# A change to a kernel

A Trainium2 kernel in raw Bass. Each change is traced through the code before it is run; then its result is given, and at the end why.

## The inputs

From the reference program:

~~~python
kernel_name = 'mk_seq_postln_d2_jaxref_r4_8a5948'
~~~

The reference program's inputs, by name, type and shape:

~~~text
L0_attn_x: float32 [4, 1024, 256]
L0_attn_Wq: float32 [256, 256]
L0_attn_Wk: float32 [256, 256]
L0_attn_Wv: float32 [256, 512]
L0_attn_Wg: float32 [256, 512]
L0_attn_Wgk1: float32 [256, 16]
L0_attn_Wgk2: float32 [16, 256]
L0_attn_bgk2: float32 [256]
L0_attn_Wo: float32 [512, 256]
L0_attn_rms_w: float32 [128]
L0_ffn_ln_gamma: float32 [256]
L0_ffn_ln_beta: float32 [256]
L0_ffn_router_w: float32 [8, 256]
L0_ffn_gate_up_w: float32 [8, 1536, 256]
L0_ffn_down_w: float32 [8, 256, 768]
L0_ffn_shared_gate_up_w: float32 [512, 256]
L0_ffn_shared_down_w: float32 [256, 256]
L1_attn_Wq: float32 [512, 256]
L1_attn_bq: float32 [512]
L1_attn_Wk: float32 [512, 256]
L1_attn_bk: float32 [512]
L1_attn_Wv: float32 [256, 256]
L1_attn_bv: float32 [256]
L1_attn_Wo: float32 [256, 256]
L1_attn_bo: float32 [256]
L1_attn_head_norm_w: float32 [16, 16]
L1_attn_lq1: float32 [16, 16]
L1_attn_lk1: float32 [16, 16]
L1_attn_lq2: float32 [16, 16]
L1_attn_lk2: float32 [16, 16]
L1_ffn_Wr: float32 [256, 8]
L1_ffn_Wi: float32 [8, 256, 256]
L1_ffn_Wo: float32 [8, 256, 256]
~~~

## The kernel

This version passes the check below. Parts that the changes do not touch are left out, as marked.

~~~python
from collections import namedtuple
from contextlib import ExitStack
import numpy as np
import concourse.bass as bass
from concourse import mybir
F32 = mybir.dt.float32
BF16 = mybir.dt.bfloat16
F32R = mybir.dt.float32r
I32 = mybir.dt.int32
U32 = mybir.dt.uint32
NT = 71
ALU = mybir.AluOpType
ACT = mybir.ActivationFunctionType
AX = mybir.AxisListType.X
# ... lines 15 to 59 left out
def gla(nc, A, K, PS, D, own):
    ctx = ExitStack()
    S = GLA(K.banks[0])
# ... lines 63 to 73 left out
    GAM, BET, RW = sb("GAM", [128, 256]), sb("BET", [128, 256]), sb("RW", [128, 2, 32])
    SEL = sb("SEL", [128, 16])
    TRI, MSK = sb("TRI", [128, 128]), sb("MSK", [128, 128], I32)
    XTS = [sb(f"XTS{i}", [128, 2, 4, 128]) for i in range(2)]
    XS = [sb(f"XS{i}", [128, 4, 256]) for i in range(2)]
    NTT = sb("NTT", [128, 2, 4, 128])
    XG = sb("XG", [128, 512])
    GA, GE, GG = sb("GA", [128, 1024]), sb("GE", [128, 1024]), sb("GG", [128, 1024])
    EP, EM = sb("EP", [128, 2, 512]), sb("EM", [128, 2, 512])
    QG = sb("QG", [128, 2, 512])
    KD, KG = sb("KD", [128, 2, 512]), sb("KG", [128, 2, 512])
    KZ = sb("KZ", [128, 4, 256])
    V = sb("V", [128, 4, 512])
    AT = sb("AT", [128, 16, 128])
    SG = sb("SG", [128, 4, 512])
    Y, YT = sb("Y", [128, 4, 512]), sb("YT", [128, 16, 128])
    ST8 = sb("S", [128, 2, 2, 4, 128])
    SQ = sb("SQ", [128, 128])
    WIN = [sb(f"WIN{i}", [128, 1536]) for i in HALF]
    WPH = [sb(f"WPH{i}", [128, 1536], F16) for i in HALF]
    WPL = [w[:].bitcast(F16)[:, 0:1536] for w in WIN]
    SS, SL, SR = sb("SS", [128, 16]), sb("SL", [128, 16]), sb("SR", [128, 16])
    raw = {n: (Y if n in "qv" else YT)[:].rearrange("p a b -> p (a b)")[:, c:c + 2 * w].rearrange("p (k w) -> p k w", k=2)
           for n, c, w in (("q", 0, 256), ("k", 0, 256), ("v", 1024, 512), ("g", 1024, 512))}
    squares = [GA[:, 0:512], GA[:, 512:1024], GE[:, 0:512], GE[:, 512:1024]]
    finished = {0: 1, 2: 2, 1: 3, 3: 4}
    xt_ld, xs_ld, xs_st = (S.g_xt0, S.g_xt1), (S.g_xs0, S.g_xs1), (S.g_st0, S.g_st1)
    piece_ld, piece_st = (S.g_ws0, S.g_ws1), (S.g_wst0, S.g_wst1)
    nth = lambda t: 16 * (t // 2 + 1)
    scale_of = lambda n: 2 * (n // 3) + n % 3 if n % 3 < 2 else 16 + n // 3
    ctx.close()
    turned = [list(range(8))]
    for t in range(8):
        turned.append([turned[-1][r] for r in (1, 2, 6, 3, 4, 5, 7, 0)])
    def out_banks(t):
        places = ((7, 0, 5, 6), (5, 6), (5, 6)) if t < 8 else ((3, 4, 6, 7), (3, 4), (6, 7))
        return (*([turned[t][i] for i in p] for p in places), turned[t][5 if t < 8 else 3])
    def logit_bank(u):
        return turned[u + 2][0] if u < 6 else out_banks(u + 1)[3]
    def sp(e, side):
        for d, n in ((K.EPS, "c_eps"), (K.IDN, "c_idn"), (K.IREV, "c_irev"), (W1, "wgk1")):
            e.dma_start(d[:], A[n]).then_inc(S.g_ld_first, 16)
        e.dma_start(XTS[0][:].rearrange("p k b s -> p (k b) s"), A["xt"][0]).then_inc(S.g_xt0, 16)
        e.dma_start(W2[:], A["wgk2"]).then_inc(S.g_ld_first, 16)
        for n in "qkvg":
            e.dma_start(raw[n], A[f"w{n}0"]).then_inc(S.g_ld_w, 16)
        for d, n in ((TRI, "c_tri"), (MSK, "c_msk"), (RMS, "rms"), (WO, "wo0")):
            e.dma_start(d[:], A[n]).then_inc(S.g_ld_tri, 16)
        e.dma_start(XTS[1][:].rearrange("p k b s -> p (k b) s"), A["xt"][1]).then_inc(S.g_xt1, 16)
        for t in HALF:
            e.dma_start(XS[t][:], x_in[:, :, t, :]).then_inc(xs_ld[t], 16)
        for d, n in ((GAM, "gam"), (BET, "bet"), (RW, "rw"), (SEL, "c_sel")):
            e.dma_start(d[:], A[n]).then_inc(S.g_ld_out, 16)
        def weights(n):
            if n > 1:
                e.wait_ge(piece_st[n % 2], 32 * (n // 2))
            j = 1536 * (n % 3)
            e.dma_start(WIN[n % 2][:], A["we"][n // 3][:, j:j + 1536]).then_inc(piece_ld[n % 2], 16)
        def pairs(n):
            j = n % 3
            e.wait_ge(S.wplo, n + 1)
            for d, o in ((WPH, (0, 1536, 6144)[j]), (WPL, (3072, 4608, 7680)[j])):
                e.dma_start(D.WP[n // 3][:, o:o + 1536], d[n % 2][:, 0:1536]).then_inc(piece_st[n % 2], 16)
        weights(0)
        weights(1)
        e.wait_ge(S.g_ld_out, 64)
        for d, n in ((D.XR[0:128, :], 256), (D.XN[0:128, 0:256], 256), (D.XN[0:128, 256:260], 4)):
            e.dma_start(d, GAM[:, 0:n]).then_inc(S.g_nst, 16)
        for t in range(9):
            if t == 8:
                side.ahead_experts(e)
            if t > 0:
                pairs(3 * t - 1)
            if t < 6:
                e.wait_ge(S.xlo, t + 1)
                e.wait_ge(S.pe_x1, t + 1)
                e.dma_start(XTS[t % 2][:].rearrange("p k b s -> p (k b) s"), A["xt"][t + 2]).then_inc(xt_ld[t % 2], 16)
            if t < 8:
# ... lines 152 to 159 stand in the diff
                u = t - 1
                e.wait_ge(S.mv, 2 * u + 2)
                e.dma_start(x_out[:, :, u, :], XS[u % 2][:]).then_inc(xs_st[u % 2], 16)
            if t < 7:
                weights(3 * t + 3)
            if t > 0:
                if u + 2 < 8:
                    e.wait_ge(xs_st[u % 2], nth(u))
                    e.wait_ge(S.nr, u + 1)
                    e.dma_start(XS[u % 2][:], x_in[:, :, u + 2, :]).then_inc(xs_ld[u % 2], 16)
                e.wait_ge(S.nr, u + 1)
                e.dma_start(xn_out[:, :, u, :], nav[:, :, u, :]).then_inc(S.g_nst, 16)
    def pool(e):
        for d, z in ((AT, 0.0), (ST8, 0.0)):
            e.memset(d[:], z).then_inc(S.g_cleared, 1)
        for t in range(9):
            u = t - 1
            if t < 8:
                for h in HALF:
                    lastc = EP[:, h, :].rearrange("p (c s) -> p c s", s=64)[:, :, 63:64].to_broadcast([128, 8, 64])
                    e.wait_ge(S.kd, 2 * t + h + 1)
                    e.wait_ge(S.ep, 2 * t + h + 1)
                    if t > 0:
                        e.wait_ge(S.pe_kz, 2 * t)
                    e.tensor_tensor(KG[:, h, :].rearrange("p (c s) -> p c s", s=64), KD[:, h, :].rearrange("p (c s) -> p c s", s=64),
                                    lastc, ALU.mult).then_inc(S.kg, 1)
                if t == 0:
                    e.wait_ge(S.g_ld_tri, 64)
                    e.tensor_scalar(WO[:], WO[:], RMS[:, 0:1], None, ALU.mult).then_inc(S.wor, 1)
    def act(e, side):
        def explog():
            e.preload_act_table_set("natural_log_exp_and_others")
        def high(n):
            c, w, p = scale_of(n), WIN[n % 2], WPH[n % 2]
            e.wait_ge(piece_ld[n % 2], 16 * (n // 2 + 1))
            if n > 1:
                e.wait_ge(piece_st[n % 2], 32 * (n // 2))
            k = own.act.on(e.activation(p[:], w[:], ACT.Square, accum_out=K.WSS[:, c:c + 1]))
            e.wait_ge(own.act.sem, k)
            k = own.act.on(e.activation(K.WSC[:, c:c + 1], K.WSS[:, c:c + 1], ACT.Ln, bias=K.EPS[:, 3:4], scale=2.0 ** -30))
            e.wait_ge(own.act.sem, k)
            k = own.act.on(e.activation(K.WSC[:, c:c + 1], K.WSC[:, c:c + 1], ACT.Exp, scale=-0.5))
            e.wait_ge(own.act.sem, k)
            e.activation(p[:], w[:], ACT.Copy, scale=K.WSC[:, c:c + 1]).then_inc(S.wphi, 1)
        def turned_logits(u):
            e.wait_ge(S.pe_x1, u + 3)
            e.wait_ge(S.pe_lg, u)
            e.activation(XG[:, 256:512], PS[:, logit_bank(u), 256:512], ACT.Copy).then_inc(S.xg, 1)
        def gate_rows(t):
            e.wait_ge(S.pe_x1, t + 1)
            if t > 0:
                e.wait_ge(S.pe_g2, 2 * t)
            n = 512 if t > 1 else 256
            e.activation(XG[:, 0:n], PS[:, turned[t][0], 0:n], ACT.Identity, bias=K.EPS[:, 4:5], scale=1.0).then_inc(S.xg, 1)
        def roots(t, p):
            c = slice(8 * p, 8 * p + 8)
            e.wait_ge(S.sm, 4 * t + 2 * p + 2)
            rsqrt(e, own.act, K, SR[:, c], SS[:, c], SL[:, c], 1.0 / 128, 0).then_inc(S.sr, 1)
        for t in range(9):
            u = t - 1
            bank = turned[t]
            yt_bank = out_banks(t)[0]
            if t == 0:
                e.wait_ge(S.g_xt0, 16)
                e.activation(XTH[:], XTS[0][:], ACT.Copy).then_inc(S.xhi, 1)
                e.wait_ge(S.g_ld_w, 64)
                for n in "qkvg":
                    e.activation(WH[n][0][:], raw[n], ACT.Copy).then_inc(S.whi, 1)
            if t < 8:
                if t == 0:
                    gate_rows(0)
                explog()
                for p in HALF:
                    kb, c = bank[5 + p], slice(512 * p, 512 * p + 512)
                    e.wait_ge(S.pe_g2, 2 * t + p + 1)
# ... lines 235 to 293 left out
                rsqrt(e, own.act, K, K.RS[:, 0:4], K.MV[:, 0:4, 1], K.LV[:, 0:4], 1.0, 0).then_inc(S.rs, 1)
            if t < 8:
                if t < 7:
                    e.wait_ge(xt_ld[(t + 1) % 2], nth(t + 1))
                    e.wait_ge(S.pe_g, 4 * t + 4)
                    e.activation(XTH[:], XTS[(t + 1) % 2][:], ACT.Copy).then_inc(S.xhi, 1)
            if t == 8:
                side.silu(e, 1, 0)
                side.silu(e, 1, 1)
                turned_logits(7)
            if t < 8:
                high(3 * t + 2)
                if t == 0:
                    e.wait_ge(S.g_ld_out, 64)
                    for i, d in enumerate((GAM, BET)):
                        n = own.act.on(e.activation(GE[:, 256 * i:256 * i + 256], d[:], ACT.Square, accum_out=K.GBN[:, i:i + 1]))
                    e.wait_ge(own.act.sem, n)
                if t > 0:
                    for k in HALF:
                        e.wait_ge(S.pe_nt, 2 * u + k + 1)
                        if u > 0:
                            e.wait_ge(S.pe_x1, u + 2)
                        e.activation(NTT[:, k], rows(PS[:, out_banks(t)[2][k], :]), ACT.Copy).then_inc(S.ntt, 1)
                for b in QUAD:
                    e.wait_ge(S.pe_o, 8 * t + 4 + finished[b])
                    e.wait_ge(S.gg, 2 * t + 2)
                    if t == 7 and b == 3:
                        e.wait_ge(S.sm, 4 * t + 1)
                    e.activation(squares[0] if t == 7 and b == 3 else squares[b], PS[:, bank[(3, 4, 7, 0)[b]], :], ACT.Square).then_inc(S.sq, 1)
                    if b == 2:
                        roots(t, 0)
                if t == 7:
                    side.turned_x(e, 0)
                else:
                    gate_rows(t + 1)
                roots(t, 1)
    def dve(e, side):
        def low(n):
            c, w, h, l = scale_of(n), WIN[n % 2], WPH[n % 2], WPL[n % 2]
            e.wait_ge(S.wphi, n + 1)
            e.scalar_tensor_tensor(out=l, in0=w[:], scalar=K.WSC[:, c:c + 1], in1=h[:], op0=ALU.mult, op1=ALU.subtract).then_inc(S.wplo, 1)
        for t in range(9):
            u = t - 1
            bank = turned[t]
            _, wo_bank, nt_bank, lg_bank = out_banks(t)
            xu = [XS[u % 2][:, b, :] for b in QUAD]
            if t == 0:
                e.wait_ge(S.xhi, 1)
                e.tensor_tensor(XTL[:], XTS[0][:], XTH[:].bitcast(F32), ALU.subtract).then_inc(S.xlo, 1)
                for i, n in enumerate("qkvg"):
                    e.wait_ge(S.whi, i + 1)
                    e.tensor_tensor(WH[n][1][:], raw[n], WH[n][0][:].bitcast(F32), ALU.subtract).then_inc(S.wlo, 1)
            if t < 8:
                for p in HALF:
                    c = slice(512 * p, 512 * p + 512)
                    e.wait_ge(S.ga, 2 * t + p + 1)
                    if t > 0:
                        e.wait_ge(S.pe_tri, 2 * t)
                    e.scalar_tensor_tensor(out=GG[:, c], in0=PS[:, bank[5 + p], :], scalar=0.0, in1=GA[:, c],
                                           op0=ALU.min, op1=ALU.subtract).then_inc(S.gg, 1)
                for h in HALF:
                    e.wait_ge(S.ep, 2 * t + h + 1)
                    e.wait_ge(S.pe_qk, 4 * t + h + 1)
                    if t > 0:
                        e.wait_ge(S.pe_o, 8 * t)
                    e.scalar_tensor_tensor(out=QG[:, h, :], in0=PS[:, bank[1 + h], :], scalar=0.125, in1=EP[:, h, :],
                                           op0=ALU.mult, op1=ALU.mult).then_inc(S.qg, 1)
                    e.wait_ge(S.em, 2 * t + h + 1)
                    e.wait_ge(S.pe_qk, 4 * t + 2 + h + 1)
                    if t > 0:
                        e.wait_ge(S.pe_at, 4 * t)
                        e.wait_ge(S.kg, 2 * t)
                    e.tensor_tensor(KD[:, h, :], PS[:, bank[3 + h], :], EM[:, h, :], ALU.mult).then_inc(S.kd, 1)
            for p in HALF:
                if t > 0:
                    e.wait_ge(S.pe_wo, 2 * u + p + 1)
# ... lines 370 to 377 stand in the diff
            if t == 8:
                side.gate_up(e, 0, 1)
            if t < 8:
                for h in HALF:
                    for hh in HALF:
                        i = 2 * h + hh
                        e.wait_ge(S.pe_at, 4 * t + i + 1)
                        if t == 0:
                            e.wait_ge(S.g_cleared, 1)
                            e.wait_ge(S.g_ld_tri, 64)
                        else:
                            e.wait_ge(S.pe_ob, t)
                        for p in HALF:
# ... lines 391 to 402 stand in the diff
                e.wait_ge(S.rs, 2 * u + 2)
                if u == 0:
                    e.wait_ge(S.g_ld_out, 64)
                for b in QUAD:
                    n = own.dve.on(e.scalar_tensor_tensor(out=nav[:, b, u, :], in0=xu[b], scalar=K.MV[:, b, 0:1], in1=GAM[:], op0=ALU.subtract, op1=ALU.mult))
                for b in QUAD:
                    e.wait_ge(own.dve.sem, n - 3 + b)
                    a = e.scalar_tensor_tensor(out=nav[:, b, u, :], in0=nav[:, b, u, :], scalar=K.RS[:, b:b + 1], in1=BET[:], op0=ALU.mult, op1=ALU.add)
                a.then_inc(S.nr, 1)
            def bring_logits(u):
                e.wait_ge(S.pe_lg, u + 1)
                e.tensor_copy(lgv[:, :, u, :].rearrange("p (h j) e -> p h j e", h=2),
                              PS[:, logit_bank(u), 0:32].rearrange("p (j h e) -> p h j e", j=2, h=2)).then_inc(S.lg, 1)
            def gated(b):
                for hd in QUAD:
                    c = slice(128 * hd, 128 * hd + 128)
                    e.wait_ge(S.sr, 2 * t + b // 2 + 1)
                    e.wait_ge(S.sga, 4 * t + b + 1)
                    if t > 0:
                        e.wait_ge(S.pe_yt, 4 * t)
                    a = e.scalar_tensor_tensor(out=Y[:, b, c], in0=PS[:, bank[(3, 4, 7, 0)[b]], c],
                                               scalar=SR[:, 4 * b + hd:4 * b + hd + 1], in1=SG[:, b, c], op0=ALU.mult, op1=ALU.mult)
                a.then_inc(S.yy, 1)
            def turn_out():
                for k in HALF:
                    e.wait_ge(S.pe_nt, 2 * u + k + 1)
                    e.wait_ge(S.pe_lg, u)
                    e.tensor_copy(NTT[:, k], rows(PS[:, nt_bank[k], :])).then_inc(S.ntt, 1)
            if t < 8:
                for c in HALF:
                    for h in HALF:
                        for b in QUAD:
                            i = 16 * t + 8 * c + 4 * h + b
                            ecol = EP[:, h, 128 * b + 64 * c + 63:128 * b + 64 * c + 64]
                            e.wait_ge(S.pe_sk, 2 * t + h + 1)
                            if c == 1:
                                e.wait_ge(S.pe_o, 8 * t + 4)
                            if i >= 8:
                                e.wait_ge(S.ss, i - 7)
                            else:
                                e.wait_ge(S.g_cleared, 2)
                            e.scalar_tensor_tensor(out=ST8[:, 1 - c, h, b, :], in0=ST8[:, c, h, b, :], scalar=ecol,
                                                   in1=PS[:, bank[(5, 1)[c] + h], 128 * b:128 * b + 128], op0=ALU.mult, op1=ALU.add).then_inc(S.ss, 1)
                if t < 7:
                    e.wait_ge(S.xhi, t + 2)
                    e.tensor_tensor(XTL[:], XTS[(t + 1) % 2][:], XTH[:].bitcast(F32), ALU.subtract).then_inc(S.xlo, 1)
                for b in QUAD:
                    src = squares[0] if t == 7 and b == 3 else squares[b]
                    e.wait_ge(S.sq, 4 * t + b + 1)
                    if t > 0:
                        e.wait_ge(S.sr, 2 * t - 1 + b // 2)
                    e.tensor_reduce(SS[:, 4 * b:4 * b + 4], src.rearrange("p (h v) -> p h v", h=4), AX, ALU.add).then_inc(S.sm, 1)
                    if b == 2:
                        gated(0)
                        gated(1)
                gated(2)
                gated(3)
                if t > 0:
                    bring_logits(u)
                if t < 7:
                    low(3 * t + 2)
            else:
                side.gate_up(e, 1, 0)
                side.gate_up(e, 1, 1)
                turn_out()
            if t == 8:
                bring_logits(7)
            if t == 7:
                side.gate_up(e, 0, 0)
                low(23)
    def pe(e, side):
        idn = K.IDN
        def project(o, n, b, k, start, stop):
            return mm3(e, o, XTH[:, k, b, :], XTL[:, k, b, :], WH[n][0][:, k, :], WH[n][1][:, k, :], start, stop)
        def strips(o, w, x):
# ... lines 478 to 492 left out
        for t in range(9):
# ... lines 494 to 581 left out
            if t < 8:
                for h in HALF:
                    e.wait_ge(S.qg, 2 * t + 2)
                    e.wait_ge(S.kd, 2 * t + 2)
                    for b in QUAD:
                        c = slice(128 * b, 128 * b + 128)
                        for hh in HALF:
                            r = slice(64 * hh, 64 * hh + 64)
                            a = e.matmul(PS[:, bank[1 + 2 * h + hh], c], KD[r, h, c], QG[r, h, c], start=True, stop=True)
# ... lines 591 to 630 left out
            if t < 8:
                for h in HALF:
                    e.wait_ge(S.kz, 2 * t + 2)
                    e.wait_ge(S.sga, 4 * t + h + 3)
                    for b in QUAD:
                        for c in HALF:
                            r = slice(64 * c, 64 * c + 64)
                            for hh in HALF:
                                hd = 2 * h + hh
                                a = e.matmul(PS[64 * hh:64 * hh + 64, bank[(5, 1)[c] + h], 128 * b:128 * b + 128],
                                             KZ[r, b, 64 * hd:64 * hd + 64], V[r, b, 128 * hd:128 * hd + 128], start=True, stop=True)
                    a.then_inc(S.pe_sk, 1)
                for c in HALF:
                    if c == 1 and t > 0:
                        turn_out()
                    for f in HALF:
                        if f:
                            e.wait_ge(S.pe_of, 2 * (2 * t + c + 1))
                        for n in QUAD:
# ... lines 650 to 654 left out
                            for b, hh in ((j, f), (2 + j, 1 - f)):
                                hd, r = 2 * h + hh, slice(64 * hh, 64 * hh + 64)
# ... lines 657 to 685 left out
class Vector:
# ... lines 687 to 697 left out
    def red(self, o, x, op):
        self.wait()
        return self.put(self.e.tensor_reduce(o, x, AX, op))
# ... lines 701 to 723 left out
def turned_weights(sb):
    parts = [[sb(f"WW{n}{i}", [128, 2, 512], F32R) for i in HALF] for n in "HL"]
    tables = [sb(f"CS{i}", [128, 2, 1024], F32) for i in HALF]
    return namedtuple("Turned", "high low raw squares tables")(
        parts[0], parts[1], [tables[0][:, :, 512 * i:512 * i + 512] for i in HALF], [tables[1][:, :, 512 * i:512 * i + 512] for i in HALF], tables)
LARGEST = 2.0 ** 13
MOE = group("""m_ld_cnt m_ld_shared m_ld_we m_ld_first m_xr0 m_xr1 m_st0 m_st1 m_one m_gex
    pe_snt pe_sup pe_sdn pe_cnt pe_xt pe_up pe_ht pe_dn
    snt ssu shs sxa lgs probs chosen gap gexp te gex rev gat hot pe_ss qs qr xsc xih wgt hots pe_idx idx xit si hh scl hs ht htl yo
    ww_ld ww_sq ww_ab ww_hi ww_lo pe_ww ww_mx ww_rt ww_cq cs_ld ww_cs""")
def moe(nc, A, K, PS, D, own, before):
    ctx = ExitStack()
    S = MOE(K.banks[1])
# ... lines 737 to 761 left out
    MW, MB, RW, BD, CQ = (sb(n, [128, 2]) for n in ("MW", "MB", "RTW", "BD", "CQ"))
# ... lines 763 to 853 left out
    def pool(e):
# ... lines 855 to 870 left out
        for s in range(NT + 6):
            if s < NT:
# ... lines 873 to 891 left out
    def act(e):
# ... lines 893 to 919 left out
        def high(s):
            e.wait_ge(S.pe_xt, s + 1)
            e.wait_ge(S.xsc, 3)
            if s > 1:
                e.wait_ge(S.pe_up, s - 1)
# ... lines 925 to 927 left out
        def prepare(s):
# ... lines 929 to 931 left out
            if s in (6, 7):
                e.wait_ge(S.ww_mx, 1)
# ... lines 934 to 936 left out
            if s == 12:
                e.wait_ge(S.ww_mx, 3)
                n = own.act.on(e.activation(RW[:], MW[:], ACT.Ln, scale=256.0))
                e.wait_ge(own.act.sem, n)
                e.activation(RW[:], RW[:], ACT.Exp, scale=0.5).then_inc(S.ww_rt, 1)
            if 15 <= s < 19:
# ... lines 943 to 945 left out
                e.wait_ge(S.pe_ww, 2)
# ... lines 947 to 957 left out
        for s in range(NT + 1):
            if s + 1 < NT:
                high(s + 1)
            if s < NT:
                gu = PS[:, 3 * (s % 2):3 * (s % 2) + 3, :].rearrange("p k s -> p (k s)")
                e.wait_ge(S.pe_up, s + 1)
                if s > 0:
                    e.wait_ge(S.hh, s)
# ... lines 966 to 968 left out
            if s < NT:
# ... lines 970 to 985 left out
    def dve(e):
# ... lines 987 to 1008 left out
        e.tensor_reduce(QNS[:, 2:3], PS[:, 7, 0:16], AX, ALU.add).then_inc(S.qs, 1)
# ... lines 1010 to 1052 left out
        def places(k):
# ... lines 1054 to 1075 left out
        def scales():
# ... lines 1077 to 1079 left out
            v.wait()
            v.put(e.scalar_tensor_tensor(out=UN[:], in0=UN[:], scalar=2.0 ** -30, in1=QNS[:, 2:3], op0=ALU.mult, op1=ALU.mult))
            v.put(e.tensor_scalar(IFD[:], QNS[:, 3:4], 2.0 ** -30, None, ALU.mult))
            v.put(e.reciprocal(POSR[:, 0:24], K.WSC[:]))
            v.wait()
            v.put(e.reciprocal(GSC[:], UN[:]))
            v.wait()
            v.put(e.tensor_scalar(ISC, ISC, GSC[:, 0:1], None, ALU.mult))
            for k in HALF:
                v.tt(CT, TE[:].unsqueeze(2).to_broadcast([128, 72, 8]), CNT[:, 233:241].unsqueeze(1).to_broadcast([128, 72, 8]), ALU.is_equal)
                v.tt(CT, CT, ISC.rearrange("p (x k) -> p k x", k=2)[:, k].unsqueeze(1).to_broadcast([128, 72, 8]), ALU.mult)
                v.wait()
                e.tensor_reduce(XSC[:, k, :], CT, AX, ALU.add).then_inc(S.xsc, 1)
                e.wait_ge(S.xsc, k + 1)
            v.tt(CT, TE[:].unsqueeze(2).to_broadcast([128, 72, 8]), CNT[:, 233:241].unsqueeze(1).to_broadcast([128, 72, 8]), ALU.is_equal)
            v.tt(CT, CT, ISD.unsqueeze(1).to_broadcast([128, 72, 8]), ALU.mult)
            v.wait()
            e.tensor_reduce(HSC[:], CT, AX, ALU.add).then_inc(S.xsc, 1)
            e.wait_ge(S.xsc, 3)
        hidden(3)
        tiles(0)
        added(3)
        places(0)
        hidden(4)
        added(4)
        tiles(1)
        places(1)
        hidden(5)
        number(1)
        added(5)
        index()
        experts()
        hidden(6)
        scales()
        added(6)
        hidden(7)
        added(7)
        def turned(s):
            e.wait_ge(S.xih, s + 1)
            if s > 1:
                e.wait_ge(S.pe_up, s - 1)
            for k in HALF:
                a = e.scalar_tensor_tensor(out=XIL[s % 2][:, k, :], in0=PS[:, 6 + s % 2, 128 * k:128 * k + 128], scalar=XSC[:, k, s:s + 1],
                                           in1=XIH[s % 2][:, k, :], op0=ALU.mult, op1=ALU.subtract)
            a.then_inc(S.xit, 1)
        def gate(s):
            x = XI[(s + 2) % 3]
            e.wait_ge(K.gathered[(s + 2) % 3], 16 * (s // 3 + 1))
            if s == 0:
                e.wait_ge(S.rev, 1)
            else:
                e.wait_ge(S.gat, s)
            n = own.dve.on(e.scalar_tensor_tensor(out=G2[:], in0=x[:, 256:260:2], scalar=REV[:, s:s + 1], in1=x[:, 257:260:2], op0=ALU.is_equal, op1=ALU.mult))
            e.wait_ge(own.dve.sem, n)
            if s > 2:
                e.wait_ge(S.yo, s - 2)
            e.tensor_reduce(GAT[:, s % 3:s % 3 + 1], G2[:], AX, ALU.add).then_inc(S.gat, 1)
        def turned_low(s):
            b = 3 * (s % 2)
            if s > 1:
                e.wait_ge(S.pe_dn, s - 1)
            for k, n in enumerate((512, 256)):
                c = slice(512 * k, 512 * k + n)
                e.wait_ge(S.ht, 2 * s + k + 1)
                e.scalar_tensor_tensor(out=HTL[s % 2][:, c], in0=PS[:, b + k, 0:n], scalar=HSC[:, s:s + 1], in1=HTH[s % 2][:, c],
                                       op0=ALU.mult, op1=ALU.subtract).then_inc(S.htl, 1)
        def row_scale(s):
            r = RC[:, s % 3:s % 3 + 1]
            e.wait_ge(S.hh, s + 1)
            n = own.dve.on(e.tensor_reduce(HMX[:], HI, AX, ALU.max, apply_absolute_value=True))
            e.wait_ge(own.dve.sem, n)
            if s > 2:
                e.wait_ge(S.yo, s - 2)
            n = own.dve.on(e.tensor_scalar(r, HMX[:], IFD[:, 0:1], 1e-30, ALU.mult, ALU.max))
            e.wait_ge(own.dve.sem, n)
# ... lines 1155 to 1167 stand in the diff
                e.tensor_tensor(W.low[s - 10][:], W.raw[s - 10], W.high[s - 10][:].bitcast(F32), ALU.subtract).then_inc(S.ww_lo, 1)
            if s == 13:
                e.wait_ge(S.ww_rt, 1)
                v.n = own.dve.on(e.scalar_tensor_tensor(out=BD[:], in0=RW[:], scalar=1e-15, in1=MB[:], op0=ALU.add, op1=ALU.add))
                v.wait()
                v.put(e.reciprocal(CQ[:], BD[:]))
                v.put(e.scalar_tensor_tensor(out=K.SCL[:], in0=BD[:, 0:1], scalar=0.25 * 2.0 / LARGEST / LARGEST, in1=BD[:, 1:2], op0=ALU.mult, op1=ALU.mult))
                v.wait()
                e.tensor_scalar(CQ[:], CQ[:], LARGEST / 2.0 ** 0.5, None, ALU.mult).then_inc(S.ww_cq, 1)
        turned(0)
# ... lines 1178 to 1183 stand in the diff
                if s > 0:
                    e.wait_ge(S.pe_ht, s)
                else:
                    e.wait_ge(S.m_st1, nth(7))
                e.scalar_tensor_tensor(out=HI, in0=gu[:, 768:1536], scalar=UN[:, 0:1], in1=SI[:], op0=ALU.mult, op1=ALU.mult).then_inc(S.hh, 1)
            if 0 < s <= NT:
                turned_low(s - 1)
            if s < NT:
                row_scale(s)
            if s > 1:
                d = s - 2
                e.wait_ge(S.pe_dn, d + 1)
                e.wait_ge(S.gat, d + 1)
                if d > 1:
                    e.wait_ge(y_st[d % 2], nth(d - 2))
                e.tensor_scalar(YI[d % 2][:], PS[:, 3 * ((d + 1) % 2) + 2, 0:256], GAT[:, d % 3:d % 3 + 1], RC[:, d % 3:d % 3 + 1],
                                ALU.mult, ALU.mult).then_inc(S.yo, 1)
            if s < NT:
                gate(s)
            prepare(s)
    def turn_x(e, t):
        for k in HALF:
            if t == 0:
                e.wait_ge(G.ss, 128)
            elif t < AHEAD:
                e.wait_ge((S.ssu, S.shs)[k], 2 * t - 1)
            elif t == AHEAD:
                e.wait_ge(S.sxa, 2 * t)
            else:
                e.wait_ge(S.snt, 2 * t - 1 + k)
            for b in QUAD:
                a = e.transpose(PS[:, turn_bank(t)[k], 128 * b:128 * b + 128], nav[:, b, t, 128 * k:128 * k + 128], K.IDN[:])
            a.then_inc(S.pe_snt, 1)
    def shared_up(e, t, f, o):
        c = 256 * o + 128 * f
        e.wait_ge(S.snt, 2 * t + 2)
        if t == 0:
            e.wait_ge(S.m_ld_shared, 32)
            if f == 0:
                e.wait_ge((G.ntt, G.lg)[o], (14, 7)[o])
        elif t < AHEAD:
            if f == 0:
                e.wait_ge(S.sxa, 2 * t - 1 + o)
        else:
            e.wait_ge((S.ssu, S.shs)[o], 2 * t - f)
            if f == 0:
                e.wait_ge(S.sxa, 2 * t - 1 + o)
        for k in HALF:
            a = e.matmul(PS[:, up_bank(t, f)[o], :], SGU[:, k, c:c + 128], SNT[:, k, :], start=k == 0, stop=k == 1)
        a.then_inc(S.pe_sup, 1)
    def shared_down(e, t):
        e.wait_ge(S.shs, 2 * t + 2)
        for p in HALF:
            for j in HALF:
                b = 2 * p + j
                for f in HALF:
                    a = e.matmul(PS[:, down_bank(t)[p], 256 * j:256 * j + 256], SHS[:, f, 128 * b:128 * b + 128], SDN[:, f, :], start=f == 0, stop=f == 1)
            a.then_inc(S.pe_sdn, 1)
    def pe(e):
        leave(e, K, before)
        idn = K.IDN
        high = lambda r, off, n: W16[:, bass.ds(r + off, n)]
        def up_rows(o, s, r, c):
            e.wait_ge(S.xit, s + 1)
            for k in HALF:
                a = mm3(e, o, XIH[s % 2][:, k, :], XIL[s % 2][:, k, :], high(r, 1536 * k + 512 * c, 512), high(r, 3072 + 1536 * k + 512 * c, 512), k == 0, k == 1)
            return a
        def turn(t):
            turn_x(e, t)
        def up(t):
            for f in (1, 0):
                for o in HALF:
                    shared_up(e, t, f, o)
        def down(t):
            shared_down(e, t)
        def number_rows():
            e.wait_ge(S.hots, 2)
            for i in range(64):
                k, t = i // 32, i % 32
                e.wait_ge(S.hot, 2 * k + 2)
                a = e.matmul(PS[:, 7, 0:144].rearrange("p (q s) -> p q s", q=2), ROW[k][:, t, :], TIL[k][:, :, t, :], start=i == 0, stop=i == 63)
            a.then_inc(S.pe_idx, 1)
        e.wait_ge(S.m_one, 1)
        e.matmul(PS[:, 7, 0:24], ONE[:], K.WSS[:], start=True, stop=True).then_inc(S.pe_ss, 1)
        turn(AHEAD)
        up(AHEAD)
        turn(AHEAD + 1)
        e.wait_ge(S.chosen, 1)
        e.wait_ge(S.m_ld_cnt, 32)
        e.matmul(PS[:, 6, 0:256], SLT[:], SI[:, 0:256], start=True, stop=True)
        e.wait_ge(S.m_one, 1)
        e.matmul(PS[:, 6, 256:512], ONE[:], SI[:, 0:256], start=True, stop=True).then_inc(S.pe_cnt, 1)
        down(AHEAD)
        up(AHEAD + 1)
        for t in range(AHEAD + 1, 8):
            if t < 7:
                turn(t + 1)
            down(t)
            if t < 7:
                up(t + 1)
            if t == 4:
                number_rows()
        def turn_rows(s):
            e.wait_ge(K.gathered[(s + 2) % 3], 16 * (s // 3 + 1))
            if s > 1:
                e.wait_ge(S.xit, s - 1)
            if s in (10, 11):
                e.wait_ge(S.ww_mx, s - 8)
            for k in HALF:
                a = e.transpose(PS[:, 6 + s % 2, 128 * k:128 * k + 128], XI[(s + 2) % 3][:, 128 * k:128 * k + 128], idn[:])
            a.then_inc(S.pe_xt, 1)
        def row_lengths(i, s):
            e.wait_ge(S.ww_sq, i + 1)
            for k in HALF:
                a = e.matmul(PS[:, 6 + s % 2, :], ONE[:], W.squares[i][:, k, :], start=k == 0, stop=k == 1)
            a.then_inc(S.pe_ww, 1)
        def down_rows(s, r):
            b, h, l = 3 * ((s + 1) % 2) + 2, HTH[s % 2], HTL[s % 2]
            if s == 0:
                e.wait_ge(S.m_ld_first, 16)
            if s + 2 >= NT:
                e.wait_ge(S.yo, s - 1)
            o = PS[:, b, 0:256]
            for i in range(6):
                if i in (0, 4):
                    e.wait_ge(S.ht, 2 * s + 1 + i // 4)
                for part in HALF:
                    e.matmul(o, h[:, 128 * i:128 * i + 128], high(r, 6144 + 1536 * part + 256 * i, 256), start=i + part == 0, stop=False)
            for i in range(6):
                if i in (0, 4):
                    e.wait_ge(S.htl, 2 * s + 1 + i // 4)
                a = e.matmul(o, l[:, 128 * i:128 * i + 128], high(r, 6144 + 256 * i, 256), start=False, stop=i == 5)
            a.then_inc(S.pe_dn, 1)
        turn_rows(0)
        e.wait_ge(S.sxa, 16)
        e.wait_ge(S.te, 1)
        e.wait_ge(S.m_ld_we, 144)
        places = {}
        for s in range(NT + 2):
            b0, b1 = 3 * (s % 2), 3 * ((s + 1) % 2)
            if s < NT:
                r = e.value_load(TI[0:1, s:s + 1], min_val=0, max_val=7 * 9216)
                places[s] = r
                for c in HALF:
# ... lines 1328 to 1347 stand in the diff
        e.wait_ge(S.yo, NT)
        e.wait_ge(S.ww_cs, 4)
        e.wait_ge(y_st[0], nth(NT - 1))
        e.wait_ge(y_st[1], nth(NT - 2))
    side = dict(ahead_loads=ahead_loads, ahead_experts=ahead_experts, turned_x=turned_x, silu=silu, gate_up=gate_up, add_shared=add_shared,
                turn_x=turn_x, shared_up=shared_up, shared_down=shared_down)
    return namedtuple("Stage", "pe dve act pool sp done side")(pe, dve, act, pool, sp, done, namedtuple("Side", side)(**side))
ROPE = group("""r_ld_mrc r_mrc r_ld_v r_x0 r_x1 r_x2 r_x3 r_x4 r_x5 r_x6 r_x7 r_vs0 r_vs1 r_pp0 r_pp1 r_pp2
    r_vhi r_vlo r_mv r_rs r_nm r_xn pe_rx r_xhi r_xlo pe_ab tt r_sum r_hi r_lo pe_val r_val r_ones""")
BEFORE_K = 9
F16 = mybir.dt.float16
def feed(n):
    if n < 6:
        g, i = 0, n
    else:
        g, i = (n - 6) // 7 + 1, (n - 6) % 7
        if g == 8:
            return "turn", 7, 0
        if i == 2:
            return "turn", g - 1, 0
        i -= i > 2
    return ("moments", g, i) if i < 4 else (("root", "norm")[i - 4], g, 0)
def rope(nc, A, K, PS, D, own, before):
    ctx = ExitStack()
    S = ROPE(K.banks[0])
    sb = lambda n, s, d=F32: ctx.enter_context(nc.sbuf_tensor(n, s, d))
    X = K.X
    XH, XO = sb("XH", [128, 2, 4096], F32R), sb("XO", [128, 2, 4096], F32R)
    NMR = sb("NMR", [128, 4])
    W = K.W
    WWH, WWL, CS = W.high, W.low, W.tables
    WV1, BV = sb("WV1", [128, 2, 256]), sb("BV", [128, 256])
    WVH, WVL = sb("WVH", [128, 2, 256], F32R), sb("WVL", [128, 2, 256], F32R)
    VS = [sb(f"VS{i}", [128, 4, 288]) for i in range(2)]
    BB = sb("BB", [128, 2, 4])
    NP = 3
    TT = [sb(f"TT{i}", [128, 4, 512]) for i in range(NP)]
    PP = [sb(f"PP{i}", [128, 2, 2, 512], F16) for i in range(NP)]
    x_in = D.XR[128:4224, :].rearrange("(p t) d -> p t d", p=128)
    x_ld, vs_st, pp_st = (S.r_x0, S.r_x1, S.r_x2, S.r_x3, S.r_x4, S.r_x5, S.r_x6, S.r_x7), (S.r_vs0, S.r_vs1), (S.r_pp0, S.r_pp1, S.r_pp2)
    nth = lambda t: 16 * (t // 2 + 1)
    place = lambda i: (i // 8, i // 2 % 2, i % 2, i // 4 % 2)
    ahead = lambda i: [n for n in (BEFORE_K + 2 * i, BEFORE_K + 2 * i + 1) if n < 56]
    ctx.close()
    def sp(e, fetch_first):
        leave(e, K, before)
        def residual(g):
            e.dma_start(X[:, 4 * g:4 * g + 4, :], x_in[:, 4 * g:4 * g + 4, :]).then_inc(x_ld[g], 16)
        residual(0)
        for d, n in ((BB, "bqk"), (WV1, "wv1"), (BV, "bv")):
            e.dma_start(d[:], A[n]).then_inc(S.r_ld_v, 16)
        for g in range(1, 8):
            residual(g)
        e.dma_start(K.MRF[:], A["c_mrc"]).then_inc(S.r_ld_mrc, 16)
        def store(i):
            b, qi, c, hf = place(i)
            e.wait_ge(S.r_lo, i + 1)
            e.dma_start(D.PARTS[qi, b, c, :, :, 512 * hf:512 * hf + 512].rearrange("f p s -> p f s"),
                        PP[i % NP][:].rearrange("p a h s -> p (a h) s")).then_inc(pp_st[i % NP], 16)
        for i in range(32):
            if i > 0:
                store(i - 1)
            if i in (12, 14, 16):
                if i == 12:
                    e.wait_ge(K.cleared, 2)
                    for z, n in enumerate((3, 3, 2)):
                        e.wait_ge(pp_st[z], 16 * n)
                fetch_first(e, (i - 12) // 2)
            if i % 4 == 3:
                b, q = i // 8, i // 4 % 2
                e.wait_ge(S.r_val, i // 2 + 1)
                e.dma_start(D.VP[b][:, 4 * q:4 * q + 4, :], VS[q][:]).then_inc(vs_st[q], 16)
        store(31)
    def pool(e):
        leave(e, K, before)
        clear(e, K, K.banks[1], 2)
# ... lines 1424 to 1463 left out
    def dve(e):
# ... lines 1465 to 1488 left out
        def low(i):
            e.wait_ge(S.r_hi, i + 1)
            e.tensor_tensor(PP[i % NP][:, 1, :, :], TT[i % NP][:, 0:2, :], PP[i % NP][:, 0, :, :], ALU.subtract).then_inc(S.r_lo, 1)
# ... lines 1492 to 1497 left out
        for i in range(32):
# ... lines 1499 to 1509 left out
            if i > 0:
                low(i - 1)
# ... lines 1512 to 1525 left out
        low(31)
# ... lines 1527 to 1590 left out
def attention(nc, A, K, PS, D, own, before, keep):
    S = ATT(K.banks[1])
    s4 = lambda n, s, d=F32: keep.enter_context(nc.sbuf_tensor(n, s, d))
    X = K.X
# ... lines 1595 to 1620 left out
    places, later = [K.MR[:, 128 * h:128 * h + 128] for h in HALF], K.MR[:, 256:320]
# ... lines 1622 to 1684 left out
        bank = singles[len(single_turns) % 3]
        single_turns[key] = (bank, single_freed.get(bank))
        single_freed[bank] = (sem, value)
    def turn(key, sem, value, bank=None):
# ... lines 1689 to 1919 left out
    def means(e):
        e.wait_ge(S.sq1, 32)
        e.tensor_reduce(MS[:], OB[:].rearrange("p i (h d) -> p (i h) d", d=16), AX, ALU.add).then_inc(S.ms, 1)
# ... lines 1923 to 1930 left out
    def dve(e):
        e.wait_ge(K.cleared, 2)
        def differences():
# ... lines 1934 to 1937 left out
            e.tensor_reduce(L1[:], LQ[:, 0, :].rearrange("p (h d) -> p h d", d=16), AX, ALU.add).then_inc(S.lam1, 1)
            e.wait_ge(S.lam2, 1)
            e.tensor_reduce(L2[:], LQ[:, 2, :].rearrange("p (h d) -> p h d", d=16), AX, ALU.add).then_inc(S.lam2, 1)
# ... lines 1941 to 1947 left out
        def maximum(v, u):
# ... lines 1949 to 1962 left out
            e.tensor_reduce(dst, src, AX, ALU.max).then_inc(S.mx, 1)
# ... lines 1964 to 1974 left out
        def means_of(b, c):
            e.wait_ge(S.sq1, 8 * b + 2 * c + 2)
            e.tensor_reduce(MS[:, 32 * c:32 * c + 32], OB[:, 2 * c:2 * c + 2, :].rearrange("p i (h d) -> p (i h) d", d=16), AX, ALU.add).then_inc(S.ms, 1)
# ... lines 1978 to 2047 left out
    def pe(e):
# ... lines 2049 to 2073 left out
        def maximum(v, u):
# ... lines 2075 to 2083 left out
            if masked:
                for h in HALF:
                    for x in HALF:
                        r = slice(64 * x, 64 * x + 64)
                        c = n - 128 + 64 * h
                        e.matmul(PS[:, kb + x, 0:n * len(parts)].rearrange("p (z s) -> p z s", s=n)[:, :, c:c + 64], places[h][r, :],
# ... lines 2090 to 2178 left out
def mix(nc, A, K, PS, D, own, out, at, keep):
    S, T = at.M, at.S
    X, OA, CH, CL = K.X, at.OA, at.CH, at.CL
# ... lines 2182 to 2199 left out
    use = lambda n, k: 2 * n + k
# ... lines 2201 to 2275 left out
    def dve(e):
        v = Vector(e, own.dve)
        def low(n):
            c = slice(512 * n, 512 * n + 512)
            e.wait_ge(S.zhi, n + 1)
            e.tensor_tensor(ZL[:, :, c], XF[n % 2], ZH[:, :, c].bitcast(F32), ALU.subtract).then_inc(S.zlo, 1)
# ... lines 2282 to 2332 left out
        low(0)
        at.denominators(e, 31)
        for n in range(1, 6):
            if n == 3:
                differences(0)
            low(n)
# ... lines 2339 to 2421 left out
def program(nc, A, out):
    with ExitStack() as ctx:
        PS = ctx.enter_context(nc.psum_tensor("PS", [128, 8, 512], F32))
# ... lines 2425 to 2428 left out
        small.update(NALL=sb("NALL", [128, 32, 256], F32, room))
        room.close()
        small.update(W=turned_weights(lambda n, s, d: sb(n, s, d, room)))
        room.close()
        small.update(E=sb("E", [128, 4, 4, 512], F32, room))
        room.close()
        small.update(ZH=sb("ZH", [128, 2, 4096], F32R))
        small.update(LGA=sb("LGA", [128, 32, 8], F32, first), X=None, QK=None, MRF=None, MR=None,
                     WSS=sb("WSS", [128, 24], F32, first), WSC=sb("WSC", [128, 24], F32, first), GBN=sb("GBN", [128, 2], F32, first),
                     banks=[[ctx.enter_context(nc.semaphore(f"s{i}_{j}")) for j in range(n)] for i, n in enumerate((64, 60, 22))],
                     left=ctx.enter_context(nc.semaphore("left")), cleared=ctx.enter_context(nc.semaphore("cleared")),
                     gathered=[ctx.enter_context(nc.semaphore(f"gathered{i}")) for i in range(3)], added=[ctx.enter_context(nc.semaphore(f"added{i}")) for i in range(2)])
# ... lines 2441 to 2450 left out
        K = K._replace(X=sb("X", [128, 32, 256]), QK=sb("QK", [128, 6, 2, 1024], F16), MRF=sb("MRF", [128, 320]),
                       MR=sb("MR", [128, 320], BF16))
# ... lines 2453 to 2556 left out
~~~

## The check

Each version is built for the chip and then run in the instruction-level simulator with its race detector on. The run must end, and the outputs must be finite and agree with the reference within bounds. A version can fail by a data race, a semaphore race, a deadlock, NaN or inf, wrong values, a read of memory that it has not written, or a refusal by the build. The simulator fills memory that was never written with NaN and refuses most reads of bytes that still belong to an earlier tile. The race detector takes semaphore waits and drains, with what follows from them, as order. Queue order serves between TensorE's matmuls and transposes, except in the row-tile case below; on another engine it does not order a compute instruction's write after an earlier compute instruction's read, whatever the distance. It also counts as data races, when nothing orders them, two engines on one PSUM bank and 32-partition quadrant, reads included; two matmuls from different row tiles of one tiling mode into one bank and quadrant; and two Pool instructions in which different Q7 cores both read or both write the same 16 partitions, the cores being counted from each operand's start partition. A wait on an engine's compute instruction covers its earlier compute instructions. Most reads of SBUF or PSUM bytes last written under another tensor's name are refused, padding included.

## Change 1, to the kernel above

~~~diff
--- before.py
+++ after.py
@@ -152,8 +152,8 @@
                 if t > 0:
                     weights(3 * t + 1)
                 pairs(3 * t)
+                weights(3 * t + 2)
                 pairs(3 * t + 1)
-                weights(3 * t + 2)
             if t == 7:
                 side.ahead_loads(e)
             if t > 0:
@@ -370,8 +370,8 @@
                     e.wait_ge(xs_ld[u % 2], nth(u))
                     e.tensor_tensor(XS[u % 2][:, 2 * p:2 * p + 2, :], XS[u % 2][:, 2 * p:2 * p + 2, :],
                                     PS[:, wo_bank[p], :].rearrange("p (b d) -> p b d", b=2), ALU.add).then_inc(S.xa, 1)
-                if t < 8:
-                    low(3 * t + p)
+                if p == 0 and 0 < t < 8:
+                    low(3 * t)
             if t > 0:
                 e.wait_ge(S.xa, 2 * u + 2)
                 layernorm_stats(e, own.dve, K.ST, K.MV, xu).then_inc(S.mv, 1)
@@ -391,12 +391,16 @@
                             a = e.copy_predicated(AT[:].rearrange("p (b g) s -> p b g s", b=4)[:, 2 * p:2 * p + 2, i, :], MSK[:].unsqueeze(1).to_broadcast([128, 2, 128]),
                                                   PS[:, bank[1 + i], 256 * p:256 * p + 256].rearrange("p (b s) -> p b s", b=2))
                         a.then_inc(S.at, 1)
+            if t == 0:
+                low(0)
             if t > 0:
                 e.wait_ge(S.rs, 2 * u + 1)
                 for a in layernorm_apply(e, K, xu, xu):
                     n = own.dve.on(a)
                 e.wait_ge(own.dve.sem, n)
                 layernorm_stats(e, own.dve, K.ST, K.MV, xu).then_inc(S.mv, 1)
+            if t < 8:
+                low(3 * t + 1)
             if t == 8:
                 side.add_shared(e, 0)
             if t > 0:
@@ -1155,13 +1159,13 @@
             if s > 0:
                 e.wait_ge(S.hs, s)
             e.reciprocal(SCL[:], r).then_inc(S.scl, 1)
+        def lengths(s):
+            e.wait_ge(S.pe_ww, s - 7)
+            e.tensor_reduce(MW[:, s - 8:s - 7], PS[:, 6 + s % 2, :], AX, ALU.max).then_inc(S.ww_mx, 1)
         def prepare(s):
             if s == 5:
                 e.wait_ge(S.ww_ab, 1)
                 e.tensor_reduce(MB[:], BQK, AX, ALU.max).then_inc(S.ww_mx, 1)
-            if s in (8, 9):
-                e.wait_ge(S.pe_ww, s - 7)
-                e.tensor_reduce(MW[:, s - 8:s - 7], PS[:, 6 + s % 2, :], AX, ALU.max).then_inc(S.ww_mx, 1)
             if s in (10, 11):
                 e.wait_ge(S.ww_hi, s - 9)
                 e.wait_ge(S.ww_mx, 1)
@@ -1178,6 +1182,8 @@
         for s in range(NT + 2):
             if s + 1 < NT:
                 turned(s + 1)
+            if s in (8, 9):
+                lengths(s)
             if s < NT:
                 gu = PS[:, 3 * (s % 2):3 * (s % 2) + 3, :].rearrange("p k s -> p (k s)")
                 e.wait_ge(S.si, s + 1)
@@ -1328,20 +1334,25 @@
                     if s > 1:
                         e.wait_ge(S.htl, 2 * (s - 2) + 1 + c)
                     up_rows(PS[:, b0 + c, :], s, r, c)
+                if s == 0:
+                    up_rows(PS[:, 2, :], 0, r, 2).then_inc(S.pe_up, 1)
             if s + 1 < NT:
                 turn_rows(s + 1)
-            if s < NT:
+            if s in (8, 9):
+                row_lengths(s - 8, s)
+            if 0 < s < NT:
                 if s > 2:
                     e.wait_ge(S.yo, s - 2)
                 up_rows(PS[:, b0 + 2, :], s, r, 2).then_inc(S.pe_up, 1)
-            if s in (8, 9):
-                row_lengths(s - 8, s)
+            if s == NT:
+                e.wait_ge(S.hh, NT)
+                down_rows(s - 2, places[s - 2])
             if 0 < s <= NT:
                 e.wait_ge(S.hs, s)
                 for i in range(6):
                     a = e.transpose(PS[:, b1 + i // 4, 128 * (i % 4):128 * (i % 4) + 128], HI[:, 128 * i:128 * i + 128], idn[:])
                 a.then_inc(S.pe_ht, 1)
-            if s > 1:
+            if s > 1 and s != NT:
                 down_rows(s - 2, places[s - 2])
     def done(e):
         e.wait_ge(K.cleared, 1)
~~~

### Trace

1. The hunks, in order.
- SP: `weights(3 * t + 2)` goes ahead of `pairs(3 * t + 1)`; touches `WIN`, `piece_ld`, `piece_st`.
- First DVE, p loop: `low(3t)` and `low(3t+1)` in both trips become `low(3t)` after trip p=0, for t=1..7.
- First DVE, after `copy_predicated`: `low(0)` at t=0; `low(3t+1)` after the second `layernorm_stats`. Touches `WPL`, `wphi`, `wplo`.
- MoE DVE: the length maxima (banks 6 and 7, `MW`, `pe_ww`, `ww_mx`) leave `prepare` for a place after `turned(s + 1)`.
- MoE PE: bank 2's third of row 0 goes before `turn_rows(1)`; `row_lengths` goes before the third of rows 8 and 9; at s=NT=71 `down_rows(69)` goes before the transposes, behind `wait_ge(S.hh, NT)`.

2. SP buffers. Does `weights(3t+2)` overwrite a piece still in use? It fills `WIN[n % 2]`, last holding piece n-2 = 3t, and waits `piece_st[n % 2]` at `32 * (n // 2)`. For t=0, n=2: 32, the two stores of `pairs(0)`, issued just before. For t=3, n=11: 160, pieces 1,3,5,7,9, the last from `pairs(9)`. For t=7, n=23: 352, eleven odd pieces up to 21. Each total is everything issued so far on that semaphore, so no partial completion can meet it. `pairs(3t)` waited `wplo`, hence `low(3t)`, hence `wphi`; both compute readers of `WIN` are done. `pairs(3t+1)` reads the other parity. The buffers are safe.

3. Order of the lows. `low(n)` increments `wplo` by one, and `pairs(n)` waits n+1, so ascending order matters. t=0: 0, 1, then 2 at the end. t=3: 9 at p=0, 10 after the second stats, 11 at the end. t=7: 21, 22, then `low(23)` in the `t == 7` branch. t=8: none. All 24 appear once, ascending.

4. Can the later `low(3t+1)` close a cycle? SP now sits in `pairs(3t+1)` until DVE has passed `S.rs` 2u+1. Among what DVE needs up to there: `xs_ld` for u and the `xt` load, each issued in a former trip or before the loop; `pe_wo`, `pe_at`, `pe_ob`; at t=0 `g_ld_tri`, issued before the loop. None of these lies behind `pairs(3t+1)` in SP. ACT's `high(3t)` and `high(3t+1)` stand in unprinted lines, but the lows formerly preceded the first `S.mv` of the trip, and at t=0 preceded `copy_predicated`; their highs were therefore reachable without those later results. Moving the consumer down asks nothing new of ACT.

5. `high(3t+2)` on ACT waits `piece_ld` of that piece and the stores of piece 3t. Both now follow from `pairs(3t)` and `low(3t)` alone, and the former need for `low(3t+1)` is gone. For t=0, `low(0)` comes after `copy_predicated`; the printed `high(2)` stands late in ACT's trip, after `pe_g` 4. SP next waits `mv` 2u+2, which DVE issues just before `low(3t+1)`. `weights(3t+3)` waits on `pairs(3t+1)`, already issued. No cycle there.

6. Was some write ordered only by the removed `wphi` waits? Between old and new place DVE adds into `XS` (`pe_wo`, `xs_ld`), writes `K.MV` and `K.ST`, and writes `AT` (`pe_at`, `pe_ob`). The `K.MV` reads by ACT of the former trip are closed by DVE's own `e.wait_ge(S.rs, 2 * u + 2)` of that trip. `PS[:, bank[1 + i]]` is read after `pe_at`. The printed waits carry these orders themselves.

7. MoE row 0. `up_rows(PS[:, 2, :], 0, r, 2)` waits `xit` 1 and follows `sxa` 16, `te` and `m_ld_we`. The `turn_rows(1)` it overtakes waits only a gather, which concerns `XI`. The chain for `xit` 1 is `turn_rows(0)`, ACT's `high(0)`, DVE's `turned(0)`; none needs row 1. `pe_up` 1 no longer covers `turn_rows(1)`, but `high(1)` waits `pe_xt` 2 itself.

8. `row_lengths(0, 8)` writes bank 6, which held turned row 8. Have ACT and DVE finished reading it? The earlier `up_rows` for c=0,1 waited `xit` 9, given after `turned(8)`, which itself waited `xih` 9. Yes. For s=9, bank 7 and `xit` 10 do the same. The squares: `ww_sq` 1 and 2 come from ACT's preparations, gated at s=6 and 7; these need nothing in the printed lines beyond what PE's trips 7 and 8 give.

9. Does DVE stall PE at the new place? DVE trip 8: `turned(9)` needs `xih` 10, from `pe_xt` 10, issued by `turn_rows(9)` in PE trip 8. Then `lengths(8)` needs `pe_ww` 1, issued next by PE and before `pe_up` 9. This is why PE's block had to precede the third: DVE's `hh` comes after, and PE does not await it there. PE trip 9: `turn_rows(10)` waits `ww_mx` 2; counts are 1 from `MB` at s=5, 2 from `lengths(8)`. PE trip 10: `turn_rows(11)` waits 3, from `lengths(9)`, which needs `turned(10)` (`pe_xt` 11 from PE trip 9) and `pe_ww` 2 from trip 9. It moves, and these same waits keep PE off bank 6 or 7 while DVE reads it, so no collision of the kind the Trainium skill's PSUM page describes.

10. s=71: `down_rows(69)` writes bank 3*(70%2)+2 = 2. Row 70's gate/up result is in banks 0, 1, 2. Bank 2 (columns 1024..1535) is read by DVE's `HI` instruction, covered by the new `hh` 71; ACT's half is done too, since that instruction waited `si` 71. The former output in bank 2 is d=67, covered by `yo` 68. Had the `hh` wait been missing, a race would exist; it is present.

11. Liveness at s=71. `hh` 71 needs `pe_ht` 70, given in PE trip 70. `ht` 140 comes from ACT after `pe_ht` 70; `htl` 140 from `turned_low(69)` in DVE trip 70, which waits `pe_dn` 68, given in trip 69. `hs` 71, for the transposes after, needs `row_scale(70)`, following that `turned_low`. The transposes go to banks 0 and 1, apart from bank 2. `pe_dn` 70 is given in trip 71, and s=72 runs `down_rows(70)` in bank 5 after `yo` 69. All 71 rows run once, so `pe_dn` ends at 71.

12. Weighing. No operand is new in kind, no storage is added, and arithmetic is unchanged. The riskiest access is `down_rows(69)` into bank 2 ahead of `hs`, closed by `e.wait_ge(S.hh, NT)`; next is the earlier `row_lengths`, closed by `xit`. What remains open is only ACT's unprinted placement of `high`. The forecast is a pass.

Verdict before the run: it passes the check (chance of passing: 88 in 100).

### Result

The version passed the check. It also gave the right result on a Trainium2 chip.

## Why change 1 passed

A near version failed with a data race:

~~~text
PsumBankConflict: PSUM bank conflict (core 0): PE WRITE(PS) and the earlier DVE READ(PS) both use PSUM bank 2, partitions 0-31, and nothing orders them: the earlier instruction is DVE instruction #1574 and engine PE is only synchronized with DVE instructions through #1571.
[cut]
~~~

From that version to this one:

~~~diff
--- before.py
+++ after.py
@@ -1346,4 +1346,5 @@
                 up_rows(PS[:, b0 + 2, :], s, r, 2).then_inc(S.pe_up, 1)
             if s == NT:
+                e.wait_ge(S.hh, NT)
                 down_rows(s - 2, places[s - 2])
             if 0 < s <= NT:
~~~

The riskiest move is at `s == NT`: `down_rows(69)` now precedes the transposes. It writes bank 3*(70%2)+2 = 2. Row 70's `gu` covers banks 0 to 2, and DVE forms `HI` from `gu[:, 768:1536]`, so it still reads bank 2 there.

In the starting kernel the transposes came first. Their `e.wait_ge(S.hs, s)` sat between that read and `down_rows`, through ACT lines partly left out. The move takes `down_rows` out from behind that wait, and `e.wait_ge(S.hh, NT)` replaces it: `hh` 71 is the increment on the `HI` instruction itself.

The near version lacks only that line. What `down_rows(69)` still waits for before its first matmul, `yo` 68 and `ht` 139, does not order that read. The message reports a PE write against a DVE read in bank 2, with PE synchronized through #1571 and the reader #1574. Likely #1571 is the `yo` 68 instruction, the two instructions of `gate(69)` follow, and #1574 forms `HI` for row 70; that count fits.

The rule comes from the message and the Trainium skill's PSUM page: two engines on one bank and quadrant must be ordered. On a chip the page gives `PSUM_COLLISION`; for the near version that is not run.

The trace in hindsight. The forecast was right. Step 10 decided it: it named the bank 2 read by `HI`, the new wait, and the race that its absence would make, which the near version's message confirms.

Step 12 is false in "What remains open is only ACT's unprinted placement of `high`". The producers of `ww_sq` (step 8) and of `ht` and `hs` (step 11) are also in ACT lines left out, so those parts rested on unprinted lines too, as did steps 4 and 5 for `high(3t)` and `high(3t+1)`.

Step 9 is false in "This is why PE's block had to precede the third". The third of row 8 waits only `xit` 9 and `yo` 6, both given in DVE trip 7, so with `row_lengths` left after it PE would still reach `pe_ww` 1 without DVE's trip 8; no printed wait forces that order.

Step 6 is false in that DVE "adds into `XS`" between the old and new place: both additions stand before the old `low(3t+1)`. The `XS` write that does lie between is `layernorm_apply`, behind `e.wait_ge(S.rs, 2 * u + 1)`.

The simulator pass settles these doubts for the checker's run: no deadlock and no reported race. The separate chip run gave the right result. The other counts hold, among them 160 and 352 for `piece_st`, and `ww_mx` 2 and 3.

To carry over. When a matmul group is moved ahead of a block, list the waits in that block that also protected the group's PSUM bank, and check that waits covering all the bank's earlier readers, directly or through another engine, now stand before the first write.
